# A change to a kernel

A Trainium2 kernel in raw Bass. Each change is traced through the code before it is run; then its result is given, and at the end why.

## The inputs

From the reference program:

~~~python
kernel_name = 'mk_decoder_preln_d2_seqx_r4_43e170'
~~~

The reference program's inputs, by name, type and shape:

~~~text
x: float32 [16, 112, 256]
ctx_1024: float32 [16, 375, 256]
mask_Bx1x1xS2_ik0: int32 [16, 1, 1, 375]
L0_attn_Wq: float32 [256, 1024]
L0_attn_bq: float32 [1024]
L0_attn_Wk: float32 [256, 1024]
L0_attn_bk: float32 [1024]
L0_attn_Wv: float32 [256, 1024]
L0_attn_bv: float32 [1024]
L0_attn_Wo: float32 [1024, 256]
L0_attn_bo: float32 [256]
L0_xattn_W_out: float32 [256, 256]
L0_ffn_n1_w: float32 [256]
L0_ffn_n2_w: float32 [256]
L0_ffn_wq: float32 [256, 256]
L0_ffn_wk: float32 [256, 256]
L0_ffn_wv: float32 [256, 256]
L0_ffn_wo: float32 [256, 256]
L0_ffn_qn_w: float32 [16]
L0_ffn_kn_w: float32 [16]
L0_ffn_gate_w: float32 [4, 256]
L0_ffn_e0_up: float32 [512, 256]
L0_ffn_e0_down: float32 [256, 512]
L0_ffn_e1_w1: float32 [512, 256]
L0_ffn_e1_w2: float32 [512, 256]
L0_ffn_e1_down: float32 [256, 512]
L0_ffn_e2_l1: float32 [512, 256]
L0_ffn_e2_l2: float32 [512, 512]
L0_ffn_e2_l3: float32 [512, 512]
L0_ffn_e2_l4: float32 [256, 512]
L0_ffn_e3_down: float32 [256, 256]
L0_ffn_e3_up: float32 [512, 256]
L0_ffn_e3_out: float32 [256, 512]
L1_attn_W_dq: float32 [256, 64]
L1_attn_W_uq: float32 [64, 256]
L1_attn_W_dkv: float32 [256, 64]
L1_attn_W_uk: float32 [64, 256]
L1_attn_W_uv: float32 [64, 256]
L1_attn_W_o: float32 [256, 256]
L1_xattn_q_w: float32 [256, 256]
L1_xattn_q_b: float32 [256]
L1_xattn_k_w: float32 [256, 256]
L1_xattn_k_b: float32 [256]
L1_xattn_v_w: float32 [256, 256]
L1_xattn_v_b: float32 [256]
L1_xattn_o_w: float32 [256, 256]
L1_xattn_o_b: float32 [256]
L1_ffn_packed_weight: int32 [16384]
L1_ffn_weight_scale: float32 [1]
L1_ffn_bias: float32 [256]
~~~

## The kernel

This version passes the check below. Parts that the changes do not touch are left out, as marked.

~~~python
from contextlib import ExitStack
import numpy as np
import concourse.bass as bass
from concourse import mybir
F32 = mybir.dt.float32
BF16 = mybir.dt.bfloat16
I32 = mybir.dt.int32
F32R = mybir.dt.float32r
ALU = mybir.AluOpType
ACT = mybir.ActivationFunctionType
AX_X = mybir.AxisListType.X
P = 128
B, S, D = 16, 112, 256
H, HD = 16, 16
# ... lines 15 to 19 left out
KT = D // P
# ... lines 21 to 28 left out
SLOT = 32
# ... lines 30 to 47 left out
C_ID = 0
# ... lines 49 to 60 left out
C_BLOCKS = 8 * S
C_SMALL = SLOT // 2
C_WORDS = C_BLOCKS + C_SMALL + S // 2
# ... lines 64 to 93 left out
def on(b):
    return not isinstance(b, int) or 0 <= b < B
class Counter:
    def __init__(self, sem, base):
        self.sem, self.base = sem, base
    def at(self, value):
        return value + self.base if not isinstance(value, int) else max(value, 0) and value + self.base
# ... lines 101 to 131 left out
def decoder_kernel(nc, T, out):
    ctx = ExitStack()
    with ctx:
# ... lines 135 to 139 left out
        pb = [banks[:, i, :] for i in range(8)]
        cst = sb("cst", [P, C_END])
        ident = cst[:, C_ID:C_ID + P]
# ... lines 143 to 158 left out
        def xb_(b, lo=0, hi=D):
            return X[0:S, bass.ds(b * D + lo, hi - lo)]
        def yb_(b, lo=0, hi=D):
# ... lines 162 to 185 left out
        b6 = sb("b6", [S, D])
        mask_i = sb("mask_i", [B, SC], I32)
        mask_f = sb("mask_f", [B, SC])
        area = sb("area", [P, AREA])
# ... lines 190 to 197 left out
        ld = sems("ld", "x0 x id cst bias a0 a1 a2 a3 bo wx mask c1 c2 gate e0 e1 e2 e3 d4 e5 b5 f6 pk")
        pre = sems("pre", "masks bias1 ctx2 pad scale m1 av rowbias scratch tern enc kn bx b6 cv")
        A = sems("A", "mv pc xn xb xt xte pg pj ex ph sg sm ds nd chain den rd sc bc nm wd xu")
        Bs = sems("B", "vr xq qs ue ut sg nb mt me mr st ex pv den nm ot oe kt ke cp0 cp1 cp2 cp3 cv0 cv1")
# ... lines 202 to 204 left out
        W = sems("W", "mv xn chain y mid pcc pcx xt xte qk qr sq ss rc r qkn rope xb k0 k1 k2 k3 t7 qe "
# ... lines 206 to 209 left out
        Fs = sems("F", "am sm sh sa cl sf mm st xt xte")
        for n in "mv xn xu".split():
            Fs[n] = Counter(A[n].sem, 2 * B)
        Fs["xb"] = Counter(A["xb"].sem, B)
# ... lines 214 to 216 left out
        def ln_stats(s, b):
            nc.vector.wait_ge(s["xn"].sem, s["xn"].at(b))
            nc.vector.bn_stats(stats[:, :], xb_(b)).then_inc(s["chain"].sem, 1)
        def ln_rstd(s, b, n_pc):
            nc.gpsimd.wait_ge(s["mv"].sem, s["mv"].at(b + 1))
            nc.gpsimd.tensor_tensor(rstd[:, 0:1], mv[:, 1:2], kcol[:, 1, 0:1], ALU.add).then_inc(s["pc"].sem, 1)
# ... lines 223 to 286 left out
        c_qd = [take(P, KT * 2 * S, "p (k e s) -> p k e s", k=KT, e=2) for _ in range(3)]
        c_kT = [take(P, KT * S, "p (k s) -> p k s", k=KT) for _ in range(3)]
        c_v = [take(S, H * 17, "p (h e) -> p h e", h=H) for _ in range(2)]
        c_pT = take(S, H * S)
        c_nb, c_nr, c_n3, c_rc = take(S, H), take(S, H), take(S, 3 * H), take(S, H)
        c_nT = take(3 * H, S // 2).bitcast(BF16)
# ... lines 293 to 296 left out
        row_maxima = take(P, 2 * S).bitcast(BF16)
# ... lines 298 to 302 left out
        ones_b = blocks_all[:, C_BLOCKS + C_SMALL:C_WORDS].bitcast(BF16)
# ... lines 304 to 324 left out
        F_PARTS = [(0, 8), (8, 14), (14, 16)]
# ... lines 326 to 328 left out
        def bcast(eng, dst, name, sem, parts=S):
            eng.dma_start(dst, T[name].partition_broadcast(parts)).then_inc(sem.sem, 16)
        @block.sync
        def _(sp):
# ... lines 333 to 372 left out
            def context(b, w):
                cp = Bs[f"cp{w}"].sem
                for r in range(4):
                    src = T["ctxT"][bass.ds(b, 1)].rearrange("o (k a c i) s -> a c (o i) k s", k=QUAD, a=2, c=2)[r % 2, r // 2]
                    sp.dma_start(b_ctx[w][SLOT * r:SLOT * r + HD, :, 0:SC], src).then_inc(cp, 16)
                src = mask_scratch[bass.ds(b, 1)].unsqueeze(1).to_broadcast([1, 4 * QUAD, SC])
                sp.dma_start(b_ctx[w][HD + 1:P:SLOT, :, 0:SC], src).then_inc(cp, 16)
# ... lines 380 to 382 left out
            def maxima_rows(b):
                w = b % 4
                sp.wait_ge(Bs["me"].sem, Bs["me"].at(b + 1))
                for n in range(4):
                    first = SLOT * (n // 2) + HD + n % 2
                    sp.dma_start(b_q[w][first:P:2 * SLOT, :, n // 2, :], b_nt[8 * n:8 * (n + 1), :]).then_inc(Bs["mr"].sem, 16)
# ... lines 389 to 396 left out
            maxima_rows(0)
            sp.wait_ge(pre["ctx2"].sem, 1)
            sp.wait_ge(Bs["mr"].sem, Bs["mr"].at(64))
            for n in range(2, 4):
                context(n, n)
            def ctx_loads(b, w, quarter):
                if on(b - 1) and b > 1:
                    maxima_rows(b - 1)
                if on(b + 2) and on(b - 2):
                    sp.wait_ge(Bs["st"].sem, Bs["st"].at(6 * (b - 1)))
# ... lines 407 to 409 left out
                    values(b + 1, (w + 1) % 2)
                if b == QUAD:
                    sp.dma_start(blocks_all, T["consts"][:, C_END:C_END + C_WORDS]).then_inc(ld["mask"].sem, 16)
            by_four(ctx_loads, 0, 1)
            sp.wait_ge(pre["pad"].sem, 3)
            for t in range(TILES):
# ... lines 416 to 421 stand in the diff
                       ("w1", g1, "e1"), ("w2", u1, "e1"), ("l2", l2, "e2"), ("e1_down", dn1, "e1"),
                       ("e3_down", d3, "e3"), ("l3", l3, "e2"), ("e3_up", up3, "e3"),
                       ("l4", dn2, "e2"), ("e3_out", dn3, "e3"))
            for n in range(B):
                maxima(n)
# ... lines 427 to 442 left out
            bcast(sp, wscale[:, :], "wscale", ld["f6"])
            bcast(sp, b6[:, :], "bias", ld["f6"])
# ... lines 445 to 460 left out
            for b in range(B - LATE):
                sp.wait_ge(Fs["xu"].sem, Fs["xu"].at(b + 1))
                sp.dma_start(out[b], xb_(b)).then_inc(Fs["st"].sem, 16)
            sp.wait_ge(Fs["st"].sem, Fs["st"].at(16 * B))
        @block.tensor
        def _(pe):
            T3 = nc.tensor
            def sums_a(b):
# ... lines 469 to 472 left out
                for c in range(4):
                    for r in range(4):
                        h = 4 * r + 2 * (c % 2) + c // 2
                        last = T3.matmul(pb[6][32 * r:32 * r + 32, 0:S], a_one[:, 32 * c:32 * c + 32], a_at[:, h * S:(h + 1) * S],
# ... lines 477 to 487 left out
            def output_a(b, lo=0, hi=8):
                if lo == 0:
# ... lines 490 to 494 left out
                    if b == B - 1:
                        pe.wait_ge(pre["b6"].sem, 1)
# ... lines 497 to 500 left out
            def phase_a(p):
# ... lines 502 to 529 left out
                def normed(p):
                    pe.wait_ge(A["xn"].sem, A["xn"].at(2 * p + 2))
# ... lines 532 to 571 left out
            def queries_b(b):
                pe.wait_ge(Bs["xn"].sem, Bs["xn"].at(b + 2))
# ... lines 574 to 580 left out
            def maxima_t(b, w):
                pe.wait_ge(Bs["nb"].sem, Bs["nb"].at(8 * (b + 1)))
# ... lines 583 to 585 left out
                T3.transpose(pb[7][0:2 * H, 2 * P:2 * P + S], b_nb[w % 2], ident[0:S, 0:S]).then_inc(Bs["mt"].sem, 1)
# ... lines 587 to 596 left out
            def sums_t(b):
                pe.wait_ge(Bs["ue"].sem, Bs["ue"].at(b + 1))
# ... lines 599 to 660 left out
            def turned(b, n, w):
                g, c = divmod(n, NKC)
                if n == 0:
                    pe.wait_ge(Bs["mr"].sem, Bs["mr"].at(64 * (b + 1)))
# ... lines 665 to 674 left out
                last.then_inc(Bs["st"].sem, 1)
            def weighted(b, t, v):
                g = t // 2
                pe.wait_ge(Bs["ex"].sem, Bs["ex"].at(6 * b + 3 * (g + 1)))
                if t == 0:
                    pe.wait_ge(Bs["ue"].sem, Bs["ue"].at(b))
                    pe.wait_ge(Bs["vr"].sem, Bs["vr"].at(b + 1))
                    if b == 0:
                        pe.wait_ge(pre["b6"].sem, 1)
# ... lines 684 to 703 left out
            pe.wait_ge(pre["b6"].sem, 1)
# ... lines 705 to 731 left out
            def to_columns(n):
                if B <= n < 2 * B:
                    pe.wait_ge(W["qr"].sem, W["qr"].at(n + 1))
                    for m in range(4):
                        last = T3.matmul(pb[7][:, m * S:(m + 1) * S], wuqk[:, m // 2, (m % 2) * P:(m % 2 + 1) * P],
# ... lines 737 to 753 left out
            def product_f(q):
# ... lines 755 to 759 left out
                if q == 1:
                    pe.wait_ge(W["ue"].sem, W["ue"].at(3 * B))
# ... lines 762 to 765 left out
            def columns_m(i):
                pe.wait_ge(G["xf"].sem, G["xf"].at(i + 1))
                if i < 2:
                    pe.wait_ge(W["ve"].sem, W["ve"].at(B))
                    dst = pb[1][:, i * KT * S:(i + 1) * KT * S]
                elif i == 2:
                    pe.wait_ge(W["xu"].sem, W["xu"].at(B - 2))
                    dst = pb[0]
                else:
                    pe.wait_ge(W["ex"].sem, W["ex"].at(2 * B))
                    pe.wait_ge(G["xte"].sem, G["xte"].at(i - 1))
                    dst = pb[4 + i % 2]
                transposes(g_xf[i % 2], S, KT, dst).then_inc(G["xt"].sem, 1)
# ... lines 779 to 787 left out
                products(pb[UP_BANK[m]][:, 0:GN], [up0[:, k, m * P:(m + 1) * P] for k in range(KT)],
                         [m_xfT[:, k, 0:GN] for k in range(KT)]).then_inc(M["up"].sem, 1)
            def masked(bank, kind):
                o = SLOT * bank
                for j in range(4):
                    n = min(SLOT, S - SLOT * j)
# ... lines 794 to 799 stand in the diff
                for g in range(first, last_step):
                    if 3 * B <= g < 3 * B + 2:
                        turned_f(g - 3 * B)
                    if lo == 0 and g == B:
                        columns_m(0)
                        columns_m(1)
                    if lo == 0 and g == B + 1:
                        opening(0)
                        opening(1)
                    if live(g):
                        pe.wait_ge(W["qe"].sem, W["qe"].at(g + 1))
                        for j in range(4):
                            if j % 2 == 0:
                                pe.wait_ge(W["ex"].sem, W["ex"].at(2 * (g - 1) - 1 + j // 2))
                            masked(j, g // (2 * B))
                        for k in range(KT):
                            for e in range(2):
                                for j in range(4):
                                    o, c = SLOT * j, (2 * k + e) * S
                                    last = T3.matmul(pb[2 + j][0:S, c:c + S], c_qd[g % 3][o:o + SLOT, k, e, :],
                                                     c_kT[g % 3][o:o + SLOT, k, :], start=False,
                                                     stop=(k == 1 and e == 1))
                        last.then_inc(W["sg"].sem, 1)
                    if live(g - 2):
# ... lines 824 to 826 left out
                        pe.wait_ge(W["ue"].sem, W["ue"].at(n))
                        pe.wait_ge(W["nte"].sem, W["nte"].at(min(g, hi)))
                        for t in range(4):
                            for a in range(4):
                                c = (4 * (2 * (t % 2) + a // 2) + 2 * (t // 2) + a % 2) * S
                                last = T3.matmul(pb[6][SLOT * a:SLOT * a + HD + 1, t * S:(t + 1) * S],
                                                 c_v[n % 2][:, 4 * t + a, :], c_pT[:, c:c + S], start=True, stop=True,
                                                 tile_position=(0, SLOT * a))
                        last.then_inc(W["pv"].sem, 1)
                    if live(g + 1):
                        pe.wait_ge(W["oe"].sem, W["oe"].at(g - 2))
                        pe.wait_ge(W["qe"].sem, W["qe"].at(g + 1))
                        to_columns(g + 1)
                    if live(g):
                        pe.wait_ge(W["ve"].sem, W["ve"].at(g))
                        pe.wait_ge(W["xte"].sem, W["xte"].at(min(g + 4, hi)))
                        project_v(g)
                    if live(g - 3):
                        n = g - 3
                        pe.wait_ge(W["oe"].sem, W["oe"].at(n + 1))
                        pe.wait_ge(W["xu"].sem, W["xu"].at(n))
                        pe.wait_ge(W["qr"].sem, W["qr"].at(min(g + 3, hi)))
                        if n == 3 * B - 2:
                            pe.wait_ge(Fs["xu"].sem, Fs["xu"].at(2))
# ... lines 851 to 856 stand in the diff
                        pe.wait_ge(W["qe"].sem, W["qe"].at(min(g + 2, hi)))
                        pe.wait_ge(W["oe"].sem, W["oe"].at(n))
                        for t in range(4):
                            last = T3.transpose(pb[7][0:S, t * P:(t + 1) * P], c_u[:, t * S:(t + 1) * S], ident)
                        last.then_inc(W["ut"].sem, 1)
                    if lo == 0 and g == B:
                        columns_m(2)
                    if lo == 0 and g == B + 1:
# ... lines 865 to 891 stand in the diff
                        project_qk(g + 3)
                    if live(g - 2):
                        n = g - 2
                        pe.wait_ge(W["nm"].sem, W["nm"].at(n + 1))
                        transposes(c_o, S, KT, pb[7]).then_inc(W["ot"].sem, 1)
                    if lo == 0 and g == B + 1:
                        opening(3)
                    if live(g + 4):
                        pe.wait_ge(W["xn"].sem, W["xn"].at(g + 5))
                        pe.wait_ge(W["xte"].sem, W["xte"].at(g + 4))
                        if live(g):
# ... lines 903 to 906 left out
            def second_to_third():
# ... lines 908 to 911 left out
                pe.wait_ge(Bs["nb"].sem, Bs["nb"].at(8 * B))
# ... lines 913 to 937 left out
                pe.wait_ge(W["xn"].sem, W["xn"].at(4))
# ... lines 939 to 948 left out
            def logits_of_columns():
                pe.wait_ge(ld["gate"].sem, 16)
                pe.wait_ge(G["xte"].sem, G["xte"].at(B))
                pe.wait_ge(W["ue"].sem, W["ue"].at(B))
# ... lines 953 to 1036 left out
            pe.wait_ge(W["xn"].sem, W["xn"].at(B + 4))
# ... lines 1038 to 1053 left out
        def _(pool):
            g_ = nc.gpsimd
            for i, v in enumerate((-0.5, 1e-5, RMS_EPS, 1.0 / HD, 1.0 / D)):
                g_.memset(kcol[:, i, :], v).then_inc(pre["scale"].sem, 1)
            g_.memset(b_cv[0][:, :, :, HD:HD + 1], 1.0).then_inc(pre["pad"].sem, 1)
            pool.wait_ge(pre["scale"].sem, 5)
            g_.memset(wuqk[:, :, :], 0.0).then_inc(pre["pad"].sem, 1)
            g_.memset(gate[:, :, :], 0.0).then_inc(pre["scale"].sem, 1)
            pool.wait_ge(pre["pad"].sem, 2)
            g_.memset(wuv[:, :], 0.0).then_inc(pre["pad"].sem, 1)
            def spread_values(b, u, half):
# ... lines 1065 to 1072 left out
                g_.tensor_tensor(b_cv[u][:, :, :, 0:HD], heads, zero, ALU.add).then_inc(Bs["vr"].sem, 1)
            def phase_a(b):
                if b < B:
                    ln_rstd(A, b, 2)
                if b > 1:
                    pool.wait_ge(A["xn"].sem, A["xn"].at(b - 1))
                    pool.wait_ge(ld["bo"].sem, 16)
                    g_.tensor_tensor(xb_(b - 2), xb_(b - 2), bo0, ALU.add).then_inc(A["xb"].sem, 1)
                if b == 1:
                    pool.wait_ge(A["xn"].sem, A["xn"].at(2))
                    g_.memset(area[:, B_OWN + 2 * QUAD * SCP:B_OWN + 4 * QUAD * SCP], 1.0).then_inc(pre["bx"].sem, 1)
# ... lines 1084 to 1086 left out
                    g_.memset(b_xs[:, :], 0.0).then_inc(pre["bx"].sem, 1)
                    pool.wait_ge(pre["bx"].sem, 2)
                    g_.memset(b_xs.rearrange("s (h c) -> s h c", h=H)[:, :, HD + 1:HD + 2], 16.0).then_inc(pre["bx"].sem, 1)
# ... lines 1090 to 1092 left out
            def rstd_of(n):
                pool.wait_ge(W["mv"].sem, W["mv"].at(n + 1))
                pc, c = (W["pcc"], 3 * n) if n < B else (W["pcx"], 2 * (n - B))
                g_.tensor_tensor(rstd[:, 0:1], mv[:, 1:2], kcol[:, 1, 0:1], ALU.add).then_inc(pc.sem, 1)
                pool.wait_ge(pc.sem, pc.at(c + 1))
                g_.tensor_tensor(rstd[:, 1:2], rstd[:, 0:1], kcol[:, 0, 0:1], ALU.pow).then_inc(pc.sem, 1)
            def early(g):
                if on(g + 4):
                    n = g + 4
                    pool.wait_ge(W["mid"].sem, W["mid"].at(2 * (n + 1)))
                    g_.tensor_tensor(rstd[:, 5:6], rstd[:, 4:5], kcol[:, 0, 0:1], ALU.pow).then_inc(W["pcc"].sem, 1)
                if on(g + 2):
# ... lines 1105 to 1107 left out
                    g_.tensor_tensor(c_r[n % 2], c_ss, kcol[:, 2, :], ALU.add).then_inc(W["rc"].sem, 1)
                    pool.wait_ge(W["rc"].sem, W["rc"].at(n + 1))
                    g_.tensor_tensor(c_r[n % 2], c_r[n % 2], kcol[:, 0, :], ALU.pow).then_inc(W["r"].sem, 1)
                if on(g + 5):
                    rstd_of(g + 5)
            def phase_b(b, u, half):
# ... lines 1114 to 1119 left out
                if isinstance(b, int) and b == 0:
                    pool.wait_ge(A["xu"].sem, A["xu"].at(B))
                    g_.memset(area[:, B_OWN:B_OWN + 2 * QUAD * SCP], 1.0).then_inc(pre["ctx2"].sem, 1)
# ... lines 1123 to 1126 left out
            g_.memset(c_v[0][:, :, HD:HD + 1], 1.0)
            g_.memset(c_v[1][:, :, HD:HD + 1], 1.0).then_inc(pre["cv"].sem, 1)
# ... lines 1129 to 1131 left out
            for i, (lo, hi) in enumerate(((0, SOON), (SOON, B))):
                pool.wait_ge(G["sq"].sem, G["sq"].at(hi))
                sums, factors = rms[:, lo:hi], rms[:, B + lo:B + hi]
                g_.tensor_tensor(sums, sums, kcol[:, 4, lo:hi], ALU.mult).then_inc(G["pc"].sem, 1)
                pool.wait_ge(G["pc"].sem, G["pc"].at(3 * i + 1))
                g_.tensor_tensor(sums, sums, kcol[:, 2, lo:hi], ALU.add).then_inc(G["pc"].sem, 1)
                pool.wait_ge(G["pc"].sem, G["pc"].at(3 * i + 2))
                g_.tensor_tensor(factors, sums, kcol[:, 0, lo:hi], ALU.pow).then_inc(G["pc"].sem, 1)
            def phase_g(b, u, half):
                g_.tensor_tensor(xb_(b), xb_(b), yb_(b), ALU.add).then_inc(G["xy"].sem, 1)
            pool.wait_ge(W["xu"].sem, W["xu"].at(B))
            for b in range(B):
                phase_g(b, b % 2, b // 2)
            for n in range(B, B + 4):
                rstd_of(n)
            pool.wait_ge(M["acc"].sem, M["acc"].at(ACCS * GROUPS))
            g_.memset(c_v[0][:, :, HD:HD + 1], 1.0)
# ... lines 1149 to 1165 stand in the diff
                    pool.wait_ge(ld["b5"].sem, 64)
                    g_.tensor_tensor(xb_(n % B), xb_(n % B), b5[:, 3, :], ALU.add).then_inc(W["xb"].sem, 1)
                if on(g + 2 - 2 * B):
                    n = g + 2
                    pool.wait_ge(W["rope"].sem, W["rope"].at(n - 2 * B + 1))
                    pool.wait_ge(W["t7"].sem, W["t7"].at(n))
                    g_.tensor_tensor(c_qk, c_sq, c_t2, ALU.add).then_inc(W["qkn"].sem, 1)
# ... lines 1173 to 1175 left out
        def _(act):
            a_ = nc.scalar
            def phase_a(p):
                for g in range(8):
                    act.wait_ge(A["pj"].sem, A["pj"].at(12 * p + g + 1))
                    act.wait_ge(A["ph"].sem, A["ph"].at(8 * p + g - 1))
                    a_.activation(a_e[:, g % 2, :], a_z[:, g % 2, :], ACT.Exp, bias=minus_one[:, :]).then_inc(A["ex"].sem, 1)
                if p == 2:
                    act.wait_ge(Bs["kt"].sem, 1)
                    a_.activation(b_mt.rearrange("p (b c) -> p c b", c=NKC),
                                  pb[7][0:KC, 0:NKC * B].rearrange("p (c b) -> p c b", c=NKC), ACT.Copy).then_inc(Bs["ke"].sem, 1)
                if p + 1 < B // 2:
                    normed(p + 1)
            def normed(p):
                act.wait_ge(A["xt"].sem, A["xt"].at(p + 1))
                act.wait_ge(A["pg"].sem, A["pg"].at(12 * (p - 1)))
                a_.activation(a_xnT[p % 2].rearrange("p k (i s) -> p i k s", i=2),
                              pb[7][:, 0:4 * S].rearrange("p (i k s) -> p i k s", i=2, k=KT), ACT.Copy).then_inc(A["xte"].sem, 1)
            act.wait_ge(pre["m1"].sem, 3)
            a_.activation(a_e[:, 0, 0:1], minus_one[:, :], ACT.Exp, bias=minus_one[:, :])
# ... lines 1196 to 1198 left out
            def phase_b(b, w, quarter):
                if on(b - 2):
                    act.wait_ge(Bs["pv"].sem, Bs["pv"].at(2 * (b - 1)))
                    act.wait_ge(Bs["ut"].sem, Bs["ut"].at(b - 2))
                    a_.activation(b_u, pb[6][:, 0:4 * S], ACT.Copy).then_inc(Bs["ue"].sem, 1)
                if on(b + 1):
                    act.wait_ge(Bs["xq"].sem, Bs["xq"].at(b + 2))
                    act.wait_ge(Bs["st"].sem, Bs["st"].at(6 * (b - 2)))
                    for g in range(2):
                        last = a_.activation(b_q[(w + 1) % 4][:, :, g, :], pb[7][:, 0:QN].rearrange("p (k s) -> p k s", k=QUAD), ACT.Copy,
# ... lines 1209 to 1213 left out
                if on(b - 2):
# ... lines 1215 to 1217 left out
                    a_.activation(b_oT, pb[7][:, 0:KT * S], ACT.Copy).then_inc(Bs["oe"].sem, 1)
                if on(b - 0):
                    act.wait_ge(Bs["mt"].sem, Bs["mt"].at(b + 1))
                    act.wait_ge(Bs["ot"].sem, Bs["ot"].at(b - 1))
                    act.wait_ge(Bs["mr"].sem, Bs["mr"].at(64 * (b - 0)))
                    a_.activation(b_nt, pb[7][0:2 * H, 2 * P:2 * P + S], ACT.Copy).then_inc(Bs["me"].sem, 1)
            def weights(b, n, v):
# ... lines 1225 to 1227 left out
                act.wait_ge(Bs["st"].sem, Bs["st"].at(6 * b + n + 1))
                act.wait_ge(Bs["pv"].sem, Bs["pv"].at(2 * (b - 1) + g + 1))
                x = PAIRS["t", b, n][0]
                a_.activation(b_pT[g][:, c, :, :], banks[0:KC, 2 * x:2 * x + 2, 0:QN], ACT.Exp,
                              bias=b_bias[v][:, c:c + 1]).then_inc(Bs["ex"].sem, 1)
            act.wait_ge(Bs["ke"].sem, 1)
            def columns_f(q):
                act.wait_ge(Fs["xt"].sem, Fs["xt"].at(q + 1))
                act.wait_ge(Fs["mm"].sem, Fs["mm"].at(q - 3))
                a_.activation(f_xT[q % 4].rearrange("p i k s -> p (i k s)"), pb[4 if q > 2 and q % 2 else 1][:, 0:4 * S], ACT.Identity,
                              bias=minus_round[:, :]).then_inc(Fs["xte"].sem, 1)
            def rounded_f(q):
                act.wait_ge(Fs["sm"].sem, Fs["sm"].at(9 if q == B // 2 - 1 else 6))
                act.wait_ge(Fs["xt"].sem, Fs["xt"].at(q - 3))
                for i in range(2):
                    n = 2 * q + i
                    a_.activation(f_q[q % 4][:, i * D:(i + 1) * D], f_xn[:, n * D:(n + 1) * D], ACT.Identity,
                                  bias=plus_round[0:S, :], scale=f_s[:, B + n:B + n + 1]).then_inc(Fs["sa"].sem, 1)
            def columns_m(i):
                act.wait_ge(G["xt"].sem, G["xt"].at(i + 1))
                for k in range(KT):
                    src = (pb[1][:, i * KT * S:] if i < 2 else pb[0] if i == 2 else pb[4 + i % 2])[:, k * S:(k + 1) * S]
                    if i not in SPLIT:
                        dst = m_xfT[:, k, (i - 1) * P:(i - 1) * P + S]
                    else:
                        half = SPLIT.index(i)
                        tiles = m_xfT[:, k, half * WHOLE // 2 * P:(half + 1) * WHOLE // 2 * P]
                        dst = tiles.rearrange("p (t n) -> p t n", n=P)[:, :, S:P]
                        src = src.rearrange("p (t n) -> p t n", n=PIECE)
                    last = a_.activation(dst, src, ACT.Copy, scale=n12[:, 2 + k:3 + k])
                last.then_inc(G["xte"].sem, 1)
            def gelu_of(m):
                act.wait_ge(M["up"].sem, M["up"].at(m + 1))
                a_.activation(m_h0[:, m, :], pb[UP_BANK[m]][:, 0:GN], ACT.Gelu).then_inc(M["ev"].sem, 1)
            def squares_c(n):
                act.wait_ge(W["qk"].sem, W["qk"].at(n + 1))
                act.wait_ge(W["ss"].sem, W["ss"].at(n))
                a_.activation(c_sq, pb[0][0:S, :], ACT.Square, scale=HD ** -0.5).then_inc(W["sq"].sem, 1)
                act.wait_ge(W["qkn"].sem, W["qkn"].at(n - 1))
                a_.activation(c_raw[n % 2], pb[0][0:S, :], ACT.Copy).then_inc(W["qr"].sem, 1)
            def columns_c(n):
                act.wait_ge(W["xt"].sem, W["xt"].at(n + 1))
                act.wait_ge(W["v"].sem, W["v"].at(n - 3))
                if n < B:
                    for k in range(KT):
                        last = a_.activation(c_xnT[n % 4][:, k, :], pb[1][:, k * S:(k + 1) * S], ACT.Copy,
                                             scale=n12[:, k:k + 1])
# ... lines 1275 to 1280 stand in the diff
                for e in range(2):
                    f = qn2[:, e:e + 1] if n < B else cst[:, C_PAR + e:C_PAR + e + 1]
                    a_.activation(c_qd[n % 3][:, :, e, :], pb[7][:, 0:KT * S].rearrange("p (k s) -> p k s", k=KT),
                                  ACT.Copy, scale=f)
                f = qkn[:, 1:2] if n < B else 1.0
                a_.activation(c_kT[n % 3].rearrange("p k s -> p (k s)"), pb[7][:, KT * S:2 * KT * S], ACT.Copy,
                              scale=f).then_inc(W["qe"].sem, 1)
            def attention(lo, hi, first, last_step):
                def live(n):
                    return lo <= n < hi
                for g in range(first, last_step):
                    if 3 * B <= g < 3 * B + 2:
                        columns_f(g - 3 * B)
                    if live(g + 2) and g + 2 < B:
                        squares_c(g + 2)
                    if live(g + 2) and B <= g + 2 < 2 * B:
# ... lines 1297 to 1299 left out
                        a_.activation(c_cT[n % 4], pb[0][:, 0:S], ACT.Copy).then_inc(W["qr"].sem, 1)
                    if live(g + 3):
                        columns_c(g + 3)
                    if lo == 0 and g > B + 1:
                        gelu_of(g - B - 1)
                    if live(g - 2):
# ... lines 1306 to 1308 left out
                        a_.activation(c_u, pb[6][:, 0:4 * S], ACT.Copy).then_inc(W["ue"].sem, 1)
                    if live(g + 1):
                        halves_c(g + 1)
                    if live(g - 4) and g - 4 < B:
                        n = g - 4
                        act.wait_ge(W["xu"].sem, W["xu"].at(n + 1))
# ... lines 1315 to 1324 stand in the diff
                        act.wait_ge(W["pv"].sem, W["pv"].at(n))
# ... lines 1326 to 1335 stand in the diff
                        act.wait_ge(W["wd"].sem, W["wd"].at(n))
                        a_.activation(c_oT.rearrange("p k s -> p (k s)"), pb[7][:, 0:KT * S], ACT.Copy).then_inc(W["oe"].sem, 1)
            def sums_b(b):
                act.wait_ge(Bs["pv"].sem, Bs["pv"].at(2 * (b + 1)))
                act.wait_ge(Bs["ut"].sem, Bs["ut"].at(b))
                a_.activation(b_u, pb[6][:, 0:4 * S], ACT.Copy).then_inc(Bs["ue"].sem, 1)
            def results_b(b):
                act.wait_ge(Bs["ot"].sem, Bs["ot"].at(b + 1))
                act.wait_ge(Bs["wd"].sem, Bs["wd"].at(b))
                a_.activation(b_oT, pb[7][:, 0:KT * S], ACT.Copy).then_inc(Bs["oe"].sem, 1)
# ... lines 1346 to 1367 left out
            def beside(n):
                if FT - 1 <= n < B:
                    columns_m(n)
                elif n == 17:
                    act.wait_ge(G["lt"].sem, G["lt"].at(1))
                    a_.activation(g_lt[:, 0:2 * P], pb[6][:, 0:2 * P], ACT.Copy)
                    a_.activation(g_lt[0:96, 2 * P:4 * P], pb[6][0:96, 2 * P:4 * P], ACT.Copy).then_inc(G["ls"].sem, 1)
                elif n == 18:
                    act.wait_ge(G["lg"].sem, G["lg"].at(1))
                    rows = pb[6].rearrange("p (j i e) -> p i j e", j=QUAD, i=4)
                    a_.activation(g_lg[:, 0:48].rearrange("p (i j e) -> p i j e", i=3, j=QUAD), rows[:, 0:3, :, 0:4], ACT.Copy)
                    a_.activation(g_lg[:, 48:56].rearrange("p (j e) -> p j e", j=2), rows[:, 3, 0:2, 0:4], ACT.Copy).then_inc(G["le"].sem, 1)
                elif n == 19:
                    act.wait_ge(G["wt"].sem, G["wt"].at(1))
                    a_.activation(g_b2, g_a, ACT.Exp).then_inc(G["wt"].sem, 1)
            def phase_m(i, first):
# ... lines 1384 to 1387 left out
                for n, (what, dst, m) in enumerate(plan):
# ... lines 1389 to 1392 left out
                    if what == "gelu":
                        a_.activation(dst[:, m, :], src, ACT.Gelu).then_inc(M["ev"].sem, 1)
                    elif what == "gate":
                        act.wait_ge(M["h1"].sem, M["h1"].at(4 * i + m - 1))
                        a_.activation(m_s[:, m % 2, :], src, ACT.Tanh, scale=0.5)
                        a_.activation(m_g[:, m % 2, :], src, ACT.Copy).then_inc(M["ev"].sem, 1)
                    else:
                        a_.activation(m_u[:, m % 2, :], src, ACT.Copy).then_inc(M["ev"].sem, 1)
# ... lines 1401 to 1411 left out
            for b in range(B - LATE, B):
                act.wait_ge(Fs["xu"].sem, Fs["xu"].at(b + 1))
                act.dma_start(out[b], xb_(b)).then_inc(Fs["st"].sem, 16)
        @block.vector
        def _(dve):
# ... lines 1417 to 1429 left out
            def normed(b):
                ln_apply(A, b, a_xn[b % 2], 2, (A["xt"], b // 2)).then_inc(A["xn"].sem, 1)
            def denominators(b):
                dve.wait_ge(A["ds"].sem, A["ds"].at(b + 1))
                v_.tensor_scalar(a_den, pb[6][:, 0:S], 1e-6, None, ALU.add).then_inc(A["den"].sem, 1)
# ... lines 1435 to 1443 left out
            def residual_a(b):
                dve.wait_ge(A["wd"].sem, A["wd"].at(b + 1))
                dve.wait_ge(A["xb"].sem, A["xb"].at(b + 1))
                v_.tensor_tensor(xb_(b), xb_(b), pb[6 if b == B - 1 else 7][0:S, 0:D], ALU.add).then_inc(A["xu"].sem, 1)
            def phase_a(p):
                def masked(i, n):
                    b = 2 * p + i
                    tri = cst[0:S, C_TRI:C_TRI + S].unsqueeze(1).to_broadcast([S, 4, S])
                    dve.wait_ge(A["sg"].sem, A["sg"].at(4 * b + n + 1))
                    dve.wait_ge(A["nd"].sem, A["nd"].at(b))
                    v_.tensor_tensor(a_at.rearrange("k (x j e s) -> k x e j s", x=2, j=4, e=2)[:, n // 2, n % 2],
                                     pb[2 + n % 2][0:S, 0:4 * S].rearrange("p (j s) -> p j s", j=4), tri,
                                     ALU.mult).then_inc(A["sm"].sem, 1)
                def z_of(g):
# ... lines 1458 to 1461 left out
                    v_.tensor_tensor(a_z[:, g % 2, :].rearrange("p (m s) -> p m s", m=2),
                                     pb[g % 2][:, 0:4 * S].rearrange("p (m s) -> p m s", m=2), bias,
                                     ALU.add).then_inc(A["pj"].sem, 1)
# ... lines 1465 to 1470 left out
                def v_of(i, g):
                    dve.wait_ge(A["pg"].sem, A["pg"].at(12 * p + 9 + 2 * i + g))
                    dve.wait_ge(A["nd"].sem, A["nd"].at(2 * p + i))
                    v_.tensor_tensor(a_v[:, 8 * g:8 * g + 8, :],
                                     pb[g][0:S, :].rearrange("s (h e) -> s h e", h=8),
                                     bv0[:, g * 512:(g + 1) * 512].rearrange("s (h e) -> s h e", h=8),
                                     ALU.add).then_inc(A["pj"].sem, 1)
# ... lines 1478 to 1534 left out
            def queries(b):
# ... lines 1536 to 1543 left out
                last.then_inc(Bs["xn"].sem, 1)
            def phase_b(b, u, half):
# ... lines 1546 to 1557 left out
                if on(b - 3):
                    dve.wait_ge(Bs["wd"].sem, Bs["wd"].at(b - 2))
                    v_.tensor_tensor(xb_(b - 3), xb_(b - 3), pb[7][0:S, 0:D], ALU.add).then_inc(Bs["xu"].sem, 1)
# ... lines 1561 to 1567 left out
            def highest(b, n, u):
# ... lines 1569 to 1573 left out
                v_.tensor_reduce(b_nb[u][:, 4 * a + k:4 * a + k + H + 1:H], banks[0:S, 2 * x:2 * x + 2, 0:SC], AX_X, ALU.max,
                                 negate=True).then_inc(Bs["nb"].sem, 1)
            def normalise(s, b, acc, rc, o):
                v_.reciprocal(rc.unsqueeze(2), acc[:, :, HD:HD + 1]).then_inc(s["den"].sem, 1)
                dve.wait_ge(s["den"].sem, s["den"].at(b + 1))
                v_.tensor_tensor(o.rearrange("s (h e) -> s h e", e=HD), acc[:, :, 0:HD],
                                 rc.unsqueeze(2).to_broadcast([S, H, HD]), ALU.mult).then_inc(s["nm"].sem, 1)
# ... lines 1581 to 1584 left out
            v_.tensor_scalar(bqk0[:, :], bqk0[:, :], 1.0, None, ALU.add).then_inc(pre["bias1"].sem, 1)
# ... lines 1586 to 1590 left out
            v_.memset(pb[6][:, 0:4 * S], 0.0).then_inc(pre["b6"].sem, 1)
# ... lines 1592 to 1611 left out
            def three_parts(n):
                dve.wait_ge(W["nb"].sem, W["nb"].at(2 * (n + 1)))
                dve.wait_ge(W["nt"].sem, W["nt"].at(n))
# ... lines 1615 to 1621 left out
                                     ALU.bitwise_and).then_inc(W["sp"].sem, 1)
                    dve.wait_ge(W["sp"].sem, W["sp"].at(4 * n + 2 * i + 1))
                    rest = parts[:, 2] if i else heads(c_nr)
                    v_.tensor_tensor(rest, src, part, ALU.subtract).then_inc(W["sp"].sem, 1)
                    if i == 0:
                        dve.wait_ge(W["sp"].sem, W["sp"].at(4 * n + 2))
# ... lines 1628 to 1631 left out
            def variance_c(n):
# ... lines 1633 to 1636 left out
                v_.tensor_scalar(rstd[:, 4:5], rstd[:, 3:4], RMS_EPS, None, ALU.add).then_inc(W["mid"].sem, 1)
# ... lines 1638 to 1645 left out
            def sums_c(n):
                dve.wait_ge(W["sq"].sem, W["sq"].at(n + 1))
                dve.wait_ge(W["rc"].sem, W["rc"].at(n))
                v_.tensor_reduce(c_ss, c_sq.rearrange("s (h e) -> s h e", e=HD), AX_X, ALU.add).then_inc(W["ss"].sem, 1)
            def row_c(n):
                if n < B:
# ... lines 1652 to 1657 left out
                    v_.tensor_scalar(c_h, yb_(n), rstd[:, 5:6], None, ALU.mult).then_inc(W["xn"].sem, 1)
                else:
                    dve.wait_ge(W["pcx"].sem, W["pcx"].at(2 * (n - B) + 2))
                    dve.wait_ge(W["xt"].sem, W["xt"].at(n))
                    v_.tensor_scalar(c_h, xb_(n % B), mv[:, 0:1], rstd[:, 1:2], ALU.subtract,
                                     ALU.mult).then_inc(W["xn"].sem, 1)
            def stats_c(n):
                dve.wait_ge(W["xn"].sem, W["xn"].at(n))
                if n >= 2 * B:
                    dve.wait_ge(W["xu"].sem, W["xu"].at(n - B + 1))
                if n - B in SPLIT:
                    i = SPLIT.index(n - B)
                    dve.wait_ge(ld[("e0", "e3")[i]].sem, 16 * ((2 + TILES, 3)[i] + WHOLE // 2))
                    v_.tensor_tensor(xb_(n - B, FREE), xb_(n - B, FREE), m_rest[i], ALU.add).then_inc(pre["kn"].sem, 1)
                    dve.wait_ge(pre["kn"].sem, i + 2)
                v_.bn_stats(stats[:, :], xb_(n % B)).then_inc(W["chain"].sem, 1)
# ... lines 1674 to 1676 left out
            def attention(lo, hi, first, last_step, follow):
                def live(n):
                    return lo <= n < hi
                for g in range(first, last_step):
# ... lines 1681 to 1689 left out
                    if live(g + 2) and g + 2 >= 2 * B:
# ... lines 1691 to 1693 left out
                        v_.tensor_tensor(c_z, pb[0][0:S, :], b5[:, 0:2, :].rearrange("s i n -> s (i n)"),
                                         ALU.add).then_inc(W["qr"].sem, 1)
                    if live(g):
                        dve.wait_ge(W["sg"].sem, W["sg"].at(g + 1))
                        for i in range(2):
                            v_.tensor_reduce(c_nb[:, 8 * i:8 * i + 8].rearrange("q (j n) -> q j n", j=2),
                                             banks[0:S, 2 + 2 * i:4 + 2 * i, 0:4 * S].rearrange("q j (n s) -> q j n s", n=4),
                                             AX_X, ALU.max, negate=True).then_inc(W["nb"].sem, 1)
# ... lines 1702 to 1707 left out
                        else:
                            v_.tensor_tensor(c_v[g % 2][:, :, 0:HD], src, b5[:, 2, :].rearrange("s (h e) -> s h e", h=H),
                                             ALU.add).then_inc(W["ve"].sem, 1)
                    if live(g - 3):
                        n = g - 3
                        dve.wait_ge(W["wd"].sem, W["wd"].at(n + 1))
                        if n < B:
                            v_.tensor_tensor(yb_(n, FREE), yb_(n, FREE), pb[7 if n == B - 1 else 0][0:S, 0:DO], ALU.add).then_inc(W["xu"].sem, 1)
                        else:
                            if n >= 2 * B:
                                dve.wait_ge(W["xb"].sem, W["xb"].at(n - 2 * B + 1))
                            v_.tensor_tensor(xb_(n % B), xb_(n % B), pb[0][0:S, 0:D], ALU.add).then_inc(W["xu"].sem, 1)
# ... lines 1720 to 1757 left out
            dve.wait_ge(Bs["st"].sem, Bs["st"].at(6 * (B - 2)))
# ... lines 1759 to 1795 left out
            def phase_m(i, first, last):
# ... lines 1797 to 1808 left out
                for e in range(4):
                    for j in range(PER):
# ... lines 1811 to 1816 left out
                        v_.scalar_tensor_tensor(rows, pb[4 + n % 4][:, 0:DO], g_w[:, bass.ds(t * 4 + e, 1)], rows,
                                                ALU.mult, ALU.add).then_inc(M["acc"].sem, 1)
# ... lines 1819 to 1825 left out
            dve.wait_ge(ld["f6"].sem, 32)
# ... lines 1827 to 1840 left out
                                 ALU.subtract, ALU.mult).then_inc(Fs["xn"].sem, 1)
            def f_highest(b):
                dve.wait_ge(Fs["xn"].sem, Fs["xn"].at(b + 1))
                v_.tensor_reduce(f_am[:, b:b + 1], f_xn[:, b * D:(b + 1) * D], AX_X, ALU.max,
                                 apply_absolute_value=True).then_inc(Fs["am"].sem, 1)
            def scale_f(h):
                lo, hi = F_PARTS[h]
# ... lines 1848 to 1868 left out
                    dve.wait_ge(Fs["xb"].sem, Fs["xb"].at(n + 1))
# ... lines 1870 to 1944 left out
~~~

## The check

Each version is built for the chip and then run in the instruction-level simulator with its race detector on. The run must end, and the outputs must be finite and agree with the reference within bounds. A version can fail by a data race, a semaphore race, a deadlock, NaN or inf, wrong values, a read of memory that it has not written, or a refusal by the build. The simulator fills memory that was never written with NaN and refuses most reads of bytes that still belong to an earlier tile. The race detector takes semaphore waits and drains, with what follows from them, as order. Queue order serves between TensorE's matmuls and transposes, except in the row-tile case below; on another engine it does not order a compute instruction's write after an earlier compute instruction's read, whatever the distance. It also counts as data races, when nothing orders them, two engines on one PSUM bank and 32-partition quadrant, reads included; two matmuls from different row tiles of one tiling mode into one bank and quadrant; and two Pool instructions in which different Q7 cores both read or both write the same 16 partitions, the cores being counted from each operand's start partition. A wait on an engine's compute instruction covers its earlier compute instructions. Most reads of SBUF or PSUM bytes last written under another tensor's name are refused, padding included.

## Change 1, to the kernel above

~~~diff
--- before.py
+++ after.py
@@ -416,6 +416,8 @@
                 sp.dma_start(X[S:P, (t + 1) * D + FREE:(t + 2) * D], wuv[0:PIECE, 0:DO]).then_inc(ld["e0"].sem, 16)
             def maxima(n):
                 sp.wait_ge(W["nte"].sem, W["nte"].at(n + 1))
+                if n in (B - 1, 3 * B - 1):
+                    sp.wait_ge(W["st"].sem, W["st"].at(n))
                 for j in range(4):
                     sp.dma_start(row_maxima[SLOT * j:SLOT * j + 3, :], c_nT[12 * j:12 * j + 12, :]).then_inc(W["mr"].sem, 16)
             experts = (("e0_up", up0, "e0"), ("e0_down", dn0, "e0"), ("l1", l1, "e2"),
@@ -794,6 +796,26 @@
                     rows = pb[2 + bank][SLOT * j:SLOT * j + n, 0:4 * S].rearrange("p (h s) -> p h s", h=4)
                     T3.matmul(rows, small_ident[o:o + SLOT, 0:n], mask_block[o:o + SLOT, kind, j, :].unsqueeze(1).to_broadcast([SLOT, 4, S]),
                               start=True, stop=False, tile_position=(o, SLOT * j))
+            def scores_turned(n, scored):
+                pe.wait_ge(W["mr"].sem, W["mr"].at(64 * (n + 1)))
+                for j in range(4):
+                    if j % 2 == 0:
+                        pe.wait_ge(W["nb"].sem, W["nb"].at(2 * scored - 1 + j // 2))
+                    masked(j, 2 + n // (2 * B))
+                for j in range(4):
+                    T3.matmul(pb[2 + j][0:S, 0:4 * S], ones_b[SLOT * j:SLOT * j + 3, :],
+                              row_maxima[SLOT * j:SLOT * j + 3, :], start=False, stop=False)
+                for k in range(KT):
+                    for j in range(4):
+                        o = SLOT * j
+                        last = T3.matmul(pb[2 + j][0:S, 2 * k * S:2 * (k + 1) * S], c_kT[n % 3][o:o + SLOT, k, :],
+                                         c_qd[n % 3][o:o + SLOT, k, :, :].rearrange("p e s -> p (e s)"),
+                                         start=False, stop=(k == 1))
+                last.then_inc(W["st"].sem, 1)
+            def maxima_turned(g):
+                pe.wait_ge(W["sp"].sem, W["sp"].at(4 * (g + 1)))
+                pe.wait_ge(W["ue"].sem, W["ue"].at(g - 1))
+                T3.transpose(pb[6][0:3 * H, 0:S], c_n3, ident[0:S, 0:S]).then_inc(W["nt"].sem, 1)
             def attention(lo, hi, first, last_step):
                 def live(n):
                     return lo <= n < hi
@@ -851,6 +873,8 @@
                         w, width = (wo1, DO) if n < B else (wo4, D) if n < 2 * B else (wo5, D)
                         products(pb[7 if n == B - 1 else 0][0:S, 0:width], [c_oT[:, m, :] for m in range(KT)],
                                  [w[:, m, :] for m in range(KT)]).then_inc(W["wd"].sem, 1)
+                    if g == hi:
+                        scores_turned(g - 1, hi)
                     if live(g - 2):
                         n = g - 2
                         pe.wait_ge(W["ue"].sem, W["ue"].at(n + 1))
@@ -865,27 +889,12 @@
                         opening(2)
                     if 3 * B <= g < 3 * B + 2:
                         product_f(g - 3 * B)
-                    if live(g - 1):
-                        n = g - 1
-                        pe.wait_ge(W["mr"].sem, W["mr"].at(64 * (n + 1)))
-                        for j in range(4):
-                            if j % 2 == 0:
-                                pe.wait_ge(W["nb"].sem, W["nb"].at(2 * min(g + 1, hi) - 1 + j // 2))
-                            masked(j, 2 + n // (2 * B))
-                        for j in range(4):
-                            T3.matmul(pb[2 + j][0:S, 0:4 * S], ones_b[SLOT * j:SLOT * j + 3, :],
-                                      row_maxima[SLOT * j:SLOT * j + 3, :], start=False, stop=False)
-                        for k in range(KT):
-                            for j in range(4):
-                                o = SLOT * j
-                                last = T3.matmul(pb[2 + j][0:S, 2 * k * S:2 * (k + 1) * S], c_kT[n % 3][o:o + SLOT, k, :],
-                                                 c_qd[n % 3][o:o + SLOT, k, :, :].rearrange("p e s -> p (e s)"),
-                                                 start=False, stop=(k == 1))
-                        last.then_inc(W["st"].sem, 1)
-                    if live(g):
-                        pe.wait_ge(W["sp"].sem, W["sp"].at(4 * (g + 1)))
-                        pe.wait_ge(W["ue"].sem, W["ue"].at(g - 1))
-                        T3.transpose(pb[6][0:3 * H, 0:S], c_n3, ident[0:S, 0:S]).then_inc(W["nt"].sem, 1)
+                    if g == hi - 1:
+                        maxima_turned(g)
+                    if live(g - 1) and g < hi:
+                        scores_turned(g - 1, min(g + 1, hi))
+                    if live(g) and g < hi - 1:
+                        maxima_turned(g)
                     if live(g + 3):
                         if live(g - 3):
                             pe.wait_ge(W["xu"].sem, W["xu"].at(g - 2))
@@ -1149,17 +1158,17 @@
             g_.memset(c_v[1][:, :, HD:HD + 1], 1.0).then_inc(pre["cv"].sem, 1)
             pool.wait_ge(pre["cv"].sem, 2)
             for g in range(B - 1, 3 * B + 6):
+                if on(g - 5 - 2 * B):
+                    n = g - 5 - 2 * B
+                    pool.wait_ge(Fs["xn"].sem, Fs["xn"].at(n + 1))
+                    pool.wait_ge(ld["f6"].sem, 32)
+                    g_.tensor_tensor(xb_(n), xb_(n), b6[:, :], ALU.add).then_inc(Fs["xb"].sem, 1)
                 if on(g - 4 - 2 * B):
                     n = g - 4 - 2 * B
                     pool.wait_ge(Fs["mv"].sem, Fs["mv"].at(n + 1))
                     g_.tensor_tensor(rstd_f[:, 0:1], mv_f[:, 1:2], kcol[:, 1, 0:1], ALU.add).then_inc(Fs["pc"].sem, 1)
                     pool.wait_ge(Fs["pc"].sem, Fs["pc"].at(2 * n + 1))
                     g_.tensor_tensor(rstd_f[:, 1:2], rstd_f[:, 0:1], kcol[:, 0, 0:1], ALU.pow).then_inc(Fs["pc"].sem, 1)
-                if on(g - 5 - 2 * B):
-                    n = g - 5 - 2 * B
-                    pool.wait_ge(Fs["xn"].sem, Fs["xn"].at(n + 1))
-                    pool.wait_ge(ld["f6"].sem, 32)
-                    g_.tensor_tensor(xb_(n), xb_(n), b6[:, :], ALU.add).then_inc(Fs["xb"].sem, 1)
                 if on(g + 3 - 2 * B):
                     n = g + 3
                     pool.wait_ge(W["xn"].sem, W["xn"].at(n + 1))
@@ -1275,6 +1284,10 @@
                 else:
                     last = a_.activation(c_xnT[n % 4].rearrange("p k s -> p (k s)"), pb[1][:, 0:KT * S], ACT.Copy)
                 last.then_inc(W["xte"].sem, 1)
+            def maxima_rows(n):
+                act.wait_ge(W["nt"].sem, W["nt"].at(n + 1))
+                act.wait_ge(W["mr"].sem, W["mr"].at(64 * n))
+                a_.activation(c_nT, pb[6][0:3 * H, 0:S], ACT.Copy).then_inc(W["nte"].sem, 1)
             def halves_c(n):
                 act.wait_ge(W["t7"].sem, W["t7"].at(n + 1))
                 act.wait_ge(W["st"].sem, W["st"].at(n - 2))
@@ -1315,10 +1328,12 @@
                         act.wait_ge(G["sq"].sem, G["sq"].at(n))
                         a_.activation(c_junk, yb_(n), ACT.Square, accum_out=rms[:, n:n + 1]).then_inc(G["sq"].sem, 1)
                     if lo == 0 and g == B:
-                        for i in range(3):
+                        for i in range(2):
                             columns_m(i)
                     if lo == 0 and g == B + 1:
                         gelu_of(0)
+                    if g == hi - 1:
+                        maxima_rows(g)
                     if live(g - 1):
                         n = g - 1
                         act.wait_ge(W["st"].sem, W["st"].at(n + 1))
@@ -1326,10 +1341,10 @@
                         for i in range(2):
                             a_.activation(c_pT[:, i * 8 * S:(i + 1) * 8 * S].rearrange("p (j n) -> p j n", j=2),
                                           banks[0:S, 2 + 2 * i:4 + 2 * i, 0:4 * S], ACT.Exp).then_inc(W["ex"].sem, 1)
-                    if live(g):
-                        act.wait_ge(W["nt"].sem, W["nt"].at(g + 1))
-                        act.wait_ge(W["mr"].sem, W["mr"].at(64 * g))
-                        a_.activation(c_nT, pb[6][0:3 * H, 0:S], ACT.Copy).then_inc(W["nte"].sem, 1)
+                    if lo == 0 and g == B:
+                        columns_m(2)
+                    if live(g) and g < hi - 1:
+                        maxima_rows(g)
                     if live(g - 2):
                         n = g - 2
                         act.wait_ge(W["ot"].sem, W["ot"].at(n + 1))
~~~

### Trace

1. The diff, in order:
   - SP `maxima(n)`: for n = B-1 and 3B-1, a wait `W["st"]` ≥ n before the four `row_maxima` DMAs.
   - PE: new helpers `scores_turned` (banks 2-5; waits mr, nb; increments st) and `maxima_turned` (bank 6; waits sp, ue; increments nt).
   - PE, g == hi: `scores_turned(g - 1, hi)` moves ahead of the `W["ut"]` transposes, `columns_m(2)` and `product_f`.
   - PE, g == hi-1: `maxima_turned` moves ahead of `scores_turned(g-1, ...)`; other trips keep the old order.
   - Pool: `Fs["xb"]` add of row n moves ahead of the two `Fs["pc"]` instructions of row n+1.
   - ACT: helper `maxima_rows`; at g == hi-1 it precedes the Exp of hi-2.
   - ACT, g == B: `columns_m(2)` moves behind the Exp of B-1.

2. Which hi values occur? The calls are not printed. `B <= g + 2 < 2 * B`, `3 * B <= g < 3 * B + 2`, `2 * B` inside one range and Pool's `range(B - 1, 3 * B + 6)` fit (0, B) and (B, 3B), so hi is 16 and 48. SP's tuple (15, 47) is hi-1 in both cases.

3. A middle trip, g = 5, hi = 16. PE: no `g == hi`; `scores_turned(4, 6)` then `maxima_turned(5)`. The old text had `2 * min(g + 1, hi) - 1 + j // 2`, and the helper gives `2 * scored - 1 + j // 2` with scored 6: the same 11 and 12. Operands, tile positions and flags are copied unchanged. On the first trip g = 0, `live(-1)` is false and only `maxima_turned(0)` runs. At g = 17, none of the moved calls runs. Each of scores 0..15 and each transpose 0..15 is issued once: scores 14 at g = 15, scores 15 at g = 16.

4. g = 15: does `row_maxima` get overwritten early? Formerly ACT's order was Exp(14), which waits st 15, then the copy incrementing nte to 16; SP's `nte` ≥ 16 therefore implied that scores 14 had read `row_maxima`. Now nte 16 can precede scores 14. The added line waits `W["st"].at(15)` = 15, which is scores 14's increment on its last matmul. The read precedes the DMA. For n = 47 it waits st 47, scores 46. Closed by that line.

5. Semaphore mr: PE's scores 14 waits 64*15 = 960. Could increments of maxima(15) help to meet it? They are issued only after st 15, which follows that PE wait. ACT's `maxima_rows(15)` waits mr 64*15 before raising nte to 16, and maxima(15) needs nte 16. No mixing. The same ACT wait covers the DMA reads of `c_nT`.

6. Bank 6 at g = 15. pv(13) writes `pb[6]` earlier in the trip; `maxima_turned(15)` waits ue 14, which is ACT's copy of sums 13. ACT copies the transpose, nte 16. The next bank 6 write is pv(14) at g = 16, which waits `nte` at min(16, 16) = 16. No overlap.

7. Deadlock at g = 15? PE's transpose 15 waits sp 64. `three_parts(15)` needs nb 32, from reductions of the scores issued at the top of g = 15, and nt 15 from the previous trip. The exact place of its call lies in left-out DVE lines, but no printed DVE wait names st or ex of trip 14. ACT's copy needs nt 16 and mr 960; PE's transpose needs ue 14, which stands earlier in ACT's trip. Then PE's scores 14 waits mr 960 and nb 32, then ACT's Exp(14) takes st 15. No cycle shows in the printed lines.

8. Does nte 16 previously stand in for ex in pv(14)? Formerly nte 16 followed Exp(14) on ACT; now it does not. pv(14) reads `c_pT` at g = 16, where `live(g)` is false and its ex waits are skipped. Lines 824-826 are left out. pv(15) at g = 17 has the same shape: nte is capped at 16, which never covered Exp(15), and none of its printed waits does. The passing version therefore needs an ex wait in those lines of the `live(g - 2)` block for that trip. A wait written by n covers pv(14) too, with ex 30. Nothing printed shows a form limited to the last trip.

9. g = 16, `scores_turned(15, 16)`: `masked` overwrites banks 2-5, which Exp(14) reads. Its nb waits (31, 32) cover DVE only; the ex order comes from pv(14) ahead on PE, per step 8. The old placement also had only that. mr 1024 needs maxima(15): nte 16 and st 15, both from g = 15. The preceding `products` write bank 0 and the following transposes bank 7, so no bank is shared. The row tile for bank 2+j stays at 32j throughout; different row tiles never enter one bank and quadrant here.

10. Does anything ahead of Exp(15) on ACT at g = 16 need work PE now issues later? ue 15 needs pv(14), ahead. `columns_m(0)` and `(1)` need transposes at the top of PE's trip. Formerly `columns_m(2)` also stood ahead. Now it follows Exp(15), which matches PE's order. PE's ut needs ue 15, qe 16, oe 14, all earlier ACT work. No cycle.

11. Bank 0 with the delayed ACT `columns_m(2)`. PE's write waits `W["xu"]` ≥ 14. The next write is the product of n = 14 at g = 17, waiting oe 15. ACT's oe for n = 14 comes at g = 16, after `columns_m(2)` in the new order. The Trainium skill's PSUM page makes one bank and quadrant touched by two engines at once an error; here the FIFO ACT queue and oe's completion separate them. `gelu_of` and later `columns_m` stay behind it.

12. g = 48: `product_f(0)` now follows scores 47. The wait `Fs["xu"].at(2)` before the product of n = 46 into `pb[0]` points to bank 0 for q = 0, outside banks 2-5; its own waits are left out. `columns_f(0)` on ACT needs only `turned_f(0)`, at PE's trip top.

13. Pool at g = 2B+5: xb(0) waits Fs xn 1 and f6 32; then pc(1). xn of row 0 needs pc(0), done in trip 2B+4, so no circle. Could f6 now hold pc(1) for ever? DVE's top-level `dve.wait_ge(ld["f6"].sem, 32)` stands before the final normalisation functions, so DVE already needs f6 there. Overwriting `rstd_f` for row 1 now follows xn of row 0 directly. The last xb, n = 15, is at g = 3B+4, inside the range.

14. Riskiest access: the DMA of maxima 15 and 47 into `row_maxima`, no longer protected by ACT's order; the new st wait closes it. The remaining dependence is the ex wait in left-out lines, which pv of the last row needs in any case. The forecast is a pass, with the leftover risk in a hidden SP or DVE wait.

Verdict before the run: it passes the check (chance of passing: 83 in 100).

### Result

The version passed the check.

## Why change 1 passed

A near version failed with a data race:

~~~text
RaceCondition: Single-core race (core 0)
WRITE(area) without proper synchronization with prior op READ(area) which is PE instruction #4314, but this WRITE is only synchronized with PE instructions through #4297. The current op is SDMA packets on HWDGE queue of SP (qSPDynamicHW) engines 0,1,2 (#332 on engine 0).
Prior Instruction I-6395 :  PE Matmult out=[dt.float32@banks_set+1024:[[4096, 112], [1, 448]]] in=[dt.bfloat16@area_set+14448:[[31392, 3], [1, 448]], dt.bfloat16@room_set+17952:[[18944, 3], [1, 112]]] start_tensor_calc=False stop_tensor_calc=False tile_size=(32, 128) tile_position=(0, 0) 
[cut]
~~~

From that version to this one:

~~~diff
--- before.py
+++ after.py
@@ -417,4 +417,6 @@
             def maxima(n):
                 sp.wait_ge(W["nte"].sem, W["nte"].at(n + 1))
+                if n in (B - 1, 3 * B - 1):
+                    sp.wait_ge(W["st"].sem, W["st"].at(n))
                 for j in range(4):
                     sp.dma_start(row_maxima[SLOT * j:SLOT * j + 3, :], c_nT[12 * j:12 * j + 12, :]).then_inc(W["mr"].sem, 16)
@@ -854,6 +856,4 @@
                                                  tile_position=(0, SLOT * a))
                         last.then_inc(W["pv"].sem, 1)
-                    if g == hi:
-                        scores_turned(g - 1, hi)
                     if live(g + 1):
                         pe.wait_ge(W["oe"].sem, W["oe"].at(g - 2))
@@ -874,4 +874,6 @@
                         products(pb[7 if n == B - 1 else 0][0:S, 0:width], [c_oT[:, m, :] for m in range(KT)],
                                  [w[:, m, :] for m in range(KT)]).then_inc(W["wd"].sem, 1)
+                    if g == hi:
+                        scores_turned(g - 1, hi)
                     if live(g - 2):
                         n = g - 2
~~~

At g = hi-1, `maxima_rows(g)` now precedes the Exp of hi-2 on ACT. `W["nte"]` = hi therefore no longer implies that scores hi-2 have read `row_maxima`. In the passing kernel that Exp's `act.wait_ge(W["st"].sem, W["st"].at(n + 1))` stood ahead of the copy incrementing nte and protected the buffer. Now `sp.wait_ge(W["st"].sem, W["st"].at(n))` does so for n = 15 and 47; the increment sits on the last matmul of scores 14 or 46.

The near version lacks those lines, and the detector reported an SP DMA writing `area` against a PE read. The matmul named has 3 rows of 448 = 4·112 columns, tile position (0, 0), and output `banks_set+1024`, which is bank 2. That fits the j = 0 product of `ones_b` with `row_maxima` in `scores_turned`. The trip is not named; n = 15 is likely. The rule, from the check and the message, is that the overwrite needs a semaphore after the read.

The other two hunks move the last scores behind `products`, whose `W["oe"].at(n + 1)` is 14 at g = 16. ACT issues that result copy after Exp(14), so the wait also covers Exp(14)'s reads of banks 2-5. The message reports no fault there.

On a chip. No chip run of this version is shown, and a pass in the simulator leaves that open.

The trace in hindsight. The forecast was right, and step 4 decided it: nte 16 can precede scores 14, and the added st wait of 15 closes that.

Step 9 is false in "The old placement also had only that". Before the change mr 1024 followed nte 16, and nte 16 followed Exp(14) on ACT, so the old placement had that order as well; step 8 itself says so. Step 9 also took the ex order only from pv(14), although the preceding `products` waits oe 14, which covers Exp(14) in print.

Steps 2, 7, 8, 11 and 12 rested partly on left-out lines: the calls, the place of `three_parts`, the ex wait, bank 0's "next write" and the bank of `product_f`. The pass settles in the simulator that none of them hides a fault.

To carry over. When a copy that signals a DMA is moved ahead of an instruction whose wait covered the last reader of the DMA's destination, check that a wait still orders the DMA after that reader, at the trips that were reordered.
